# A change to a kernel

A Trainium2 kernel in Tile for eight cores. Each change is traced through the code before it is run; then its result is given, and at the end why.

## The inputs

From the reference program:

~~~python
kernel_name = 'mk_sandwich_d1_jaxref_r8_1c7572'
~~~

The reference program's inputs, by name, type and shape, before any split over the cores:

~~~text
L0_attn_hidden_states: bfloat16 [2, 1024, 128]
L0_attn_W_basis: bfloat16 [64, 128]
L0_attn_W_v: bfloat16 [128, 128]
L0_attn_b_v: bfloat16 [128]
L0_attn_W_o: bfloat16 [128, 128]
L0_attn_b_o: bfloat16 [128]
L0_ffn_gate_w: bfloat16 [64, 128]
L0_ffn_gate_bias: bfloat16 [64]
L0_ffn_Wg: bfloat16 [64, 88, 128]
L0_ffn_Wu: bfloat16 [64, 88, 128]
L0_ffn_Wd: bfloat16 [64, 128, 88]
L0_ffn_Sg: bfloat16 [176, 128]
L0_ffn_Su: bfloat16 [176, 128]
L0_ffn_Sd: bfloat16 [128, 176]
~~~

## The kernel

This version passes the check below.

~~~python
import concourse.bass as bass
from concourse import mybir
BF = mybir.dt.bfloat16
F32 = mybir.dt.float32
ACT = mybir.ActivationFunctionType
ALU = mybir.AluOpType
AX = mybir.AxisListType
NEG = -1.0e30
EPS = 1e-5
EVAC = {0, 1, 2, 6, 9, 12, 15, 18}
POOL_SU = {0, 1, 2}
POOL_R = {0, 2, 4, 6, 8, 10, 12, 14, 16, 18}
def input_shard_spec():
    return {"L0_attn_hidden_states": ("core_a", None, None)}
def kernel(tc, ins, outs):
    with tc.manual_schedule():
        _body(tc, tc.nc, ins, outs[0])
def _body(tc, nc, ins, out):
    x_d = ins["L0_attn_hidden_states"][0].rearrange("(f p n) c -> p f n c", f=2, p=128)
    wg_d = ins["L0_ffn_Wg"][:, :, :].rearrange("e i h -> (e i) h")
    wu_d = ins["L0_ffn_Wu"][:, :, :].rearrange("e i h -> (e i) h")
    wd_d = ins["L0_ffn_Wd"][:, :, :]
    with (
        tc.sbuf_pool(name="const", bufs=1) as cp,
        tc.sbuf_pool(name="work", bufs=1) as wp,
        tc.sbuf_pool(name="ffn", bufs=4) as fp,
        tc.psum_pool(name="ps", bufs=1) as ps,
    ):
        def bank(k, dt=F32, name="b"):
            return ps.tile([128, 512 if dt == F32 else 1024], dt, tag=f"b{k}", name=f"{name}_{k}")
        def wt(shape, dt, name):
            return wp.tile(shape, dt, name=name)
        def ct(shape, dt, name):
            return cp.tile(shape, dt, name=name)
        x_sb = ct([128, 2, 4, 128], BF, "x_sb")
        wb = ct([64, 128], BF, "wb")
        wo = ct([128, 128], BF, "wo")
        wv = ct([128, 128], BF, "wv")
        bv = ct([128, 1], BF, "bv")
        bo = ct([1, 128], BF, "bo")
        gw = ct([64, 128], BF, "gw")
        gb = ct([1, 64], BF, "gb")
        sd = ct([128, 176], BF, "sd")
        wgT = ct([128, 5632], BF, "wgT")
        wuT = ct([128, 5632], BF, "wuT")
        wd = ct([128, 128, 44], BF, "wd")
        sgT = ct([128, 176], BF, "sgT")
        suT = ct([128, 176], BF, "suT")
        zt = ct([128, 512], BF, "zt")
        nc.gpsimd.memset(zt[:], 0.0)
        nc.sync.dma_start(out=x_sb[:, 0], in_=x_d[:, 0])
        nc.scalar.dma_start(out=x_sb[:, 1], in_=x_d[:, 1])
        nc.sync.dma_start(out=wb[:], in_=ins["L0_attn_W_basis"][:, :])
        nc.sync.dma_start(out=wo[:], in_=ins["L0_attn_W_o"][:, :])
        nc.gpsimd.dma_start(out=wv[:], in_=ins["L0_attn_W_v"][:, :])
        nc.gpsimd.dma_start(out=bv[:], in_=ins["L0_attn_b_v"][:].rearrange("(p o) -> p o", o=1))
        nc.gpsimd.dma_start(out=bo[:], in_=ins["L0_attn_b_o"][:].rearrange("(o p) -> o p", o=1))
        nc.sync.dma_start_transpose(out=wgT[:], in_=wg_d)
        nc.sync.dma_start_transpose(out=wuT[:], in_=wu_d)
        nc.sync.dma_start(out=wd[0:128:2], in_=wd_d[:, :, 0:44])
        nc.sync.dma_start(out=wd[1:128:2], in_=wd_d[:, :, 44:88])
        nc.sync.dma_start(out=sd[:], in_=ins["L0_ffn_Sd"][:, :])
        nc.sync.dma_start_transpose(out=sgT[:], in_=ins["L0_ffn_Sg"][:, :])
        nc.sync.dma_start_transpose(out=suT[:], in_=ins["L0_ffn_Su"][:, :])
        j_ve = nc.vector.snap(nc.vector.partition_id() % 4)
        epst = ct([128, 1], F32, "epst")
        nc.vector.memset(epst[:], EPS)
        ones = ct([128, 128], BF, "ones")
        nc.vector.memset(ones[:], 1.0)
        halft = ct([128, 1], F32, "halft")
        nc.vector.memset(halft[:], 0.5)
        ones1 = ct([1, 128], BF, "ones1")
        nc.vector.memset(ones1[:], 1.0)
        vaug = ct([128, 8, 129], BF, "vaug")
        nc.vector.memset(vaug[:, :, 128:129], 1.0)
        scr = ct([128, 1], F32, "scr")
        nc.scalar.activation(scr[:], epst[:], ACT.Sqrt)
        m_ac = nc.scalar.snap((3 - nc.scalar.partition_id() % 4) * 128)
        ident = ct([128, 128], BF, "ident")
        nc.gpsimd.affine_select(
            out=ident[:], in_=ones[:], pattern=[[-1, 128]], compare_op=ALU.is_equal, fill=0.0,
            base=0, channel_multiplier=1,
        )
        wq = ct([128, 7, 128], BF, "wq")
        wk = ct([128, 7, 128], BF, "wk")
        for t, sgn in ((wq, 1), (wk, -1)):
            for a, b, base in ((0, 4, 0), (4, 7, -1)):
                nc.gpsimd.affine_select(
                    out=t[:, a:b, :], in_=zt[:, 0 : (b - a) * 128].rearrange("p (n q) -> p n q", q=128),
                    pattern=[[0, b - a], [-sgn, 128]], compare_op=ALU.is_ge, fill=NEG,
                    base=base, channel_multiplier=sgn,
                )
        wq_f = wq[:].rearrange("p n q -> p (n q)")
        wk_f = wk[:].rearrange("p n q -> p (n q)")
        mq = ct([128, 512], BF, "mq")
        mk_ = ct([128, 512], BF, "mk")
        nc.gpsimd.dma_start(out=gw[:], in_=ins["L0_ffn_gate_w"][:, :])
        nc.gpsimd.dma_start(out=gb[:], in_=ins["L0_ffn_gate_bias"][:].rearrange("(o p) -> o p", o=1))
        pw = bank(0)
        def spin(k, n=256):
            for _ in range(k):
                nc.tensor.matmul(pw[:, 0:n], lhsT=zt[:, 0:128], rhs=zt[:, 0:n], start=True, stop=True)
        spin(15)
        pA = bank(1)
        nc.tensor.matmul(pA[:, 0:128], lhsT=wb[:], rhs=wb[:], start=True, stop=True)
        pT = bank(2, BF)
        nc.tensor.transpose(pT[:, 0:128], wo[:], ident[:])
        A_sb = ct([128, 128], BF, "A_sb")
        woT = ct([128, 128], BF, "woT")
        spin(3)
        xn = ct([128, 8, 128], BF, "xn")
        xnT = ct([128, 8, 128], BF, "xnT")
        xqT = ct([128, 256], BF, "xqT")
        xnT_flat = xnT[:].rearrange("p b q -> p (b q)")
        st = [wt([128, 4, 6], F32, f"st{f}") for f in range(2)]
        mv = [wt([128, 4, 2], F32, f"mv{f}") for f in range(2)]
        sdv = [wt([128, 4], F32, f"sdv{f}") for f in range(2)]
        rs = [wt([128, 4], F32, f"rs{f}") for f in range(2)]
        nmr = [wt([128, 4], F32, f"nmr{f}") for f in range(2)]
        def stats(f, n):
            nc.vector.bn_stats(st[f][:, n, :], x_sb[:, f, n, :])
        def aggr(f, n):
            nc.vector.bn_aggr(mv[f][:, n, :], st[f][:, n, :])
        def root(f):
            nc.scalar.activation(sdv[f][:], mv[f][:, :, 1], ACT.Sqrt, bias=epst[:])
        def recip(f):
            nc.vector.reciprocal(rs[f][:], sdv[f][:])
        def negmean(f):
            nc.vector.scalar_tensor_tensor(nmr[f][:], mv[f][:, :, 0], -1.0, rs[f][:], ALU.mult, ALU.mult)
        def norm(f, n, eng):
            o, i = xn[:, f * 4 + n, :], x_sb[:, f, n, :]
            if eng is nc.scalar:
                nc.scalar.activation(o, i, ACT.Identity, scale=rs[f][:, n : n + 1], bias=nmr[f][:, n : n + 1])
            else:
                eng.tensor_scalar(o, i, mv[f][:, n, 0:1], rs[f][:, n : n + 1], ALU.subtract, ALU.mult)
        def turn(f, px):
            for n in range(4):
                nc.tensor.transpose(px[:, n * 128 : (n + 1) * 128], xn[:, f * 4 + n, :], ident[:])
        for n in range(4):
            stats(0, n)
        for n in range(4):
            aggr(0, n)
        stats(1, 0)
        stats(1, 1)
        nc.scalar.copy(mq[:], wq_f[:, bass.ds(m_ac, 512)])
        root(0)
        nc.scalar.copy(A_sb[:], pA[:, 0:128])
        nc.scalar.copy(woT[:], pT[:, 0:128])
        recip(0)
        negmean(0)
        norm(0, 3, nc.gpsimd)
        norm(0, 1, nc.vector)
        norm(0, 2, nc.vector)
        norm(0, 0, nc.scalar)
        stats(1, 2)
        stats(1, 3)
        pM = bank(3)
        nc.tensor.matmul(pM[:, 0:128], lhsT=wv[:], rhs=woT[:], start=True, stop=True)
        pB = bank(4)
        nc.tensor.matmul(pB[0:1, 0:128], lhsT=bv[:], rhs=woT[:], start=True, stop=False)
        nc.tensor.matmul(pB[0:1, 0:128], lhsT=ones1[:, 0:1], rhs=bo[:], start=False, stop=True)
        M_sb = ct([128, 128], BF, "M_sb")
        spin(2)
        px0 = bank(5, BF)
        turn(0, px0)
        pSA = bank(6)
        nc.tensor.matmul(pSA[:], lhsT=ident[:], rhs=mq[:], start=True, stop=False, skip_group_check=True)
        dst0 = xnT[:, 0:4, :].rearrange("p b c -> p (b c)")
        dst1 = xnT[:, 4:8, :].rearrange("p b c -> p (b c)")
        nc.vector.tensor_copy(xqT[:, 0:128], px0[:, bass.ds(j_ve * 128, 128)])
        nc.scalar.copy(dst0[:], px0[:, 0:512])
        for n in range(4):
            aggr(1, n)
        qT = wt([128, 256], BF, "qT")
        pQA = bank(0)
        nc.tensor.matmul(pQA[:, 0:128], lhsT=A_sb[:], rhs=xqT[:, 0:128], start=True, stop=True)
        nc.scalar.copy(qT[:, 0:128], pQA[:, 0:128])
        root(1)
        recip(1)
        negmean(1)
        norm(1, 3, nc.gpsimd)
        norm(1, 1, nc.vector)
        norm(1, 2, nc.vector)
        norm(1, 0, nc.scalar)
        nc.scalar.copy(mk_[:], wk_f[:, bass.ds(m_ac, 512)])
        nc.scalar.copy(M_sb[:], pM[:, 0:128])
        b32 = ct([1, 128], F32, "b32")
        nc.scalar.copy(b32[:], pB[0:1, 0:128])
        bhi = ct([1, 128], BF, "bhi")
        nc.gpsimd.tensor_copy(bhi[:], b32[:])
        blo = ct([1, 128], BF, "blo")
        nc.gpsimd.tensor_tensor(blo[:], b32[:], bhi[:], ALU.subtract)
        def scores_t(k, grp):
            f = 0 if grp < 2 else 1
            qh = 0 if grp == 0 else 1
            pS = bank(k)
            if grp != 1:
                nc.tensor.matmul(
                    pS[:], lhsT=ident[:], rhs=mk_[:], start=True, stop=False, skip_group_check=True
                )
            for n in range(4):
                nc.tensor.matmul(
                    pS[:, n * 128 : (n + 1) * 128], lhsT=xnT[:, f * 4 + n, :], rhs=qT[:, qh * 128 : (qh + 1) * 128],
                    start=(grp == 1 and n == 0), stop=False, skip_group_check=True,
                )
            return pS
        def probs(grp, pS):
            qh = 0 if grp == 0 else 1
            nc.tensor.matmul(
                pS[:].rearrange("p (n q) -> p n q", n=4),
                lhsT=negm[:, qh : qh + 1].to_broadcast([128, 128]),
                rhs=ident[:].unsqueeze(1).to_broadcast([128, 4, 128]),
                start=False, stop=True, skip_group_check=True,
            )
        def expo(grp, pS):
            pe = wt([128, 4, 128], BF, f"pe{grp}")
            nc.scalar.activation(pe[:].rearrange("p n q -> p (n q)"), pS[:], ACT.Exp, scale=0.125)
            return pe
        def vproj(f, pV):
            for n in range(4):
                nc.tensor.matmul(
                    pV[:, n * 128 : (n + 1) * 128], lhsT=xnT[:, f * 4 + n, :], rhs=M_sb[:],
                    start=(n == 0), stop=False, skip_group_check=True,
                )
            for k, b in enumerate((bhi, blo)):
                nc.tensor.matmul(
                    pV[:].rearrange("p (n c) -> p n c", n=4), lhsT=ones1[:],
                    rhs=b[:].unsqueeze(1).to_broadcast([1, 4, 128]),
                    start=False, stop=(k == 1), skip_group_check=True,
                )
        negm = wt([128, 2], BF, "negm")
        nc.tensor.matmul(pSA[:], lhsT=qT[:, 0:128], rhs=xnT_flat[:, 0:512], start=False, stop=True, skip_group_check=True)
        pSB1 = bank(3)
        nc.tensor.matmul(pSB1[:], lhsT=ident[:], rhs=mq[:], start=True, stop=False, skip_group_check=True)
        px1 = bank(1, BF)
        turn(1, px1)
        nc.vector.tensor_copy(xqT[:, 128:256], px1[:, bass.ds(j_ve * 128, 128)])
        nc.scalar.copy(dst1[:], px1[:, 0:512])
        pQB = bank(7)
        nc.tensor.matmul(pQB[:, 0:128], lhsT=A_sb[:], rhs=xqT[:, 128:256], start=True, stop=True)
        nc.scalar.copy(qT[:, 128:256], pQB[:, 0:128])
        nc.vector.tensor_reduce(negm[:, 0:1], pSA[:], AX.X, ALU.max, negate=True)
        pS0 = scores_t(4, 0)
        pSB0 = bank(2)
        nc.tensor.matmul(pSB0[:], lhsT=qT[:, 128:256], rhs=xnT_flat[:, 0:512], start=True, stop=True)
        nc.tensor.matmul(pSB1[:], lhsT=qT[:, 128:256], rhs=xnT_flat[:, 512:1024], start=False, stop=True, skip_group_check=True)
        mB = wt([128, 2], F32, "mB")
        nc.vector.tensor_reduce(mB[:, 0:1], pSB0[:], AX.X, ALU.max)
        nc.vector.tensor_reduce(mB[:, 1:2], pSB1[:], AX.X, ALU.max)
        nc.vector.tensor_reduce(negm[:, 1:2], mB[:], AX.X, ALU.max, negate=True)
        pV0 = bank(5)
        vproj(0, pV0)
        nc.scalar.copy(vaug[:, 0:4, 0:128], pV0[:].rearrange("p (n c) -> p n c", n=4))
        nc.scalar.activation(scr[:], epst[:], ACT.Exp)
        probs(0, pS0)
        pe0 = expo(0, pS0)
        pS1 = scores_t(0, 1)
        pS2 = scores_t(1, 2)
        pV1 = bank(6)
        vproj(1, pV1)
        nc.vector.tensor_copy(vaug[:, 4:8, 0:128], pV1[:].rearrange("p (n c) -> p n c", n=4))
        def attend(pO, srcs, k, total):
            for pe, base in srcs:
                for n in range(4):
                    nc.tensor.matmul(
                        pO[:, 0:129], lhsT=pe[:, n, :], rhs=vaug[:, base + n, :],
                        start=(k == 0), stop=(k == total - 1),
                    )
                    k += 1
        pO = [bank(5, name="pO"), None]
        probs(1, pS1)
        probs(2, pS2)
        attend(pO[0], [(pe0, 0)], 0, 4)
        pe1 = expo(1, pS1)
        pe2 = expo(2, pS2)
        nc.scalar.activation(scr[:], epst[:], ACT.Sqrt)
        pG = bank(4)
        nc.tensor.matmul(pG[:, 0:64], lhsT=ones1[:], rhs=gb[:], start=True, stop=True)
        pT2 = bank(7, BF)
        nc.tensor.transpose(pT2[:, 0:64], gw[:], ident[0:64, 0:64])
        gbias = ct([128, 64], F32, "gbias")
        gwT = ct([128, 64], BF, "gwT")
        pO[1] = bank(6, name="pO")
        attend(pO[1], [(pe1, 0)], 0, 8)
        attend(pO[1], [(pe2, 4)], 4, 8)
        SE = float(EPS ** 0.5)
        hT = ct([128, 256], BF, "hT")
        hTl = ct([128, 256], BF, "hTl")
        x1 = [wt([128, 128], F32, f"x1{b}") for b in range(2)]
        hh = [wt([128, 128], BF, f"hh{b}") for b in range(2)]
        hl = [wt([128, 128], BF, f"hl{b}") for b in range(2)]
        h32 = [wt([128, 128], F32, f"h32{b}") for b in range(2)]
        w = [wt([128, 128], F32, f"w{b}") for b in range(2)]
        cols = {}
        def col(name, b, n=1):
            if (name, b) not in cols:
                cols[name, b] = wt([128, n], F32, f"{name}{b}")
            return cols[name, b]
        def ln_a(b):
            nc.vector.tensor_scalar(col("es", b)[:], pO[b][:, 128:129], SE, 0.0, ALU.mult, ALU.add)
            nc.vector.bn_stats(col("st1", b, 6)[:], pO[b][:, 0:128])
            nc.gpsimd.tensor_tensor(col("e1", b)[:], col("es", b)[:], col("es", b)[:], ALU.mult)
            nc.vector.bn_aggr(col("mv1", b, 2)[:], col("st1", b, 6)[:])
            nc.gpsimd.tensor_tensor(col("ve1", b)[:], col("mv1", b, 2)[:, 1:2], col("e1", b)[:], ALU.add)
            if b == 0:
                nc.gpsimd.tensor_tensor(col("sd1", b)[:], col("ve1", b)[:], halft[:], ALU.pow)
            else:
                nc.scalar.activation(col("sd1", b)[:], col("mv1", b, 2)[:, 1:2], ACT.Sqrt, bias=col("e1", b)[:])
            nc.gpsimd.tensor_tensor(col("e2", b)[:], col("ve1", b)[:], epst[:], ALU.mult)
        def ln_w(b):
            xq = x_sb[:, b, bass.ds(j_ve, 1), :].rearrange("p o c -> p (o c)")
            nc.vector.scalar_tensor_tensor(w[b][:], xq, col("sd1", b)[:], pO[b][:, 0:128], ALU.mult, ALU.add)
        def ln_b(b):
            nc.vector.bn_stats(col("st2", b, 6)[:], w[b][:])
            nc.vector.bn_aggr(col("mv2", b, 2)[:], col("st2", b, 6)[:])
            nc.scalar.activation(col("sd2", b)[:], col("mv2", b, 2)[:, 1:2], ACT.Sqrt, bias=col("e2", b)[:])
        def ln_c(b):
            nc.vector.reciprocal(col("r2", b)[:], col("sd2", b)[:])
            nc.vector.tensor_scalar(
                hh[b][:], w[b][:], col("mv2", b, 2)[:, 0:1], col("r2", b)[:], ALU.subtract, ALU.mult
            )
        def ln_d(b, eng):
            eng.tensor_scalar(
                h32[b][:], w[b][:], col("mv2", b, 2)[:, 0:1], col("r2", b)[:], ALU.subtract, ALU.mult
            )
            eng.tensor_tensor(hl[b][:], h32[b][:], hh[b][:], ALU.subtract)
        def resid(b):
            nc.vector.reciprocal(col("r1", b)[:], col("sd1", b)[:])
            nc.gpsimd.tensor_scalar(
                x1[b][:], w[b][:], col("mv1", b, 2)[:, 0:1], col("r1", b)[:], ALU.subtract, ALU.mult
            )
        def flip(b, k, src, dst, eng):
            pH = bank(k, BF, "pH")
            nc.tensor.transpose(pH[:, 0:128], src[b][:], ident[:])
            d = dst[:, b * 128 : (b + 1) * 128]
            if eng is nc.scalar:
                nc.scalar.copy(d, pH[:, 0:128])
            else:
                eng.tensor_copy(d, pH[:, 0:128])
        def logits(b, k):
            sl = slice(b * 128, (b + 1) * 128)
            pL = bank(k)
            nc.tensor.matmul(pL[:, 0:64], lhsT=hT[:, sl], rhs=gwT[:], start=True, stop=False)
            nc.tensor.matmul(pL[:, 0:64], lhsT=hTl[:, sl], rhs=gwT[:], start=False, stop=True)
            nc.scalar.activation(col("th", b, 64)[:], pL[:, 0:64], ACT.Tanh, scale=0.5)
        def route(b):
            V = nc.vector
            th, sc, sf = col("th", b, 64), col("sc", b, 64), col("sf", b, 64)
            m1, sf2, m2 = col("m1", b, 8), col("sf2", b, 64), col("m2", b, 8)
            gs, t8, gm, mk = col("gs", b, 8), col("t8", b, 8), col("gm", b, 8), col("mk", b, 64)
            v8, mr, wsel, ws = col("v8", b, 8), col("mr", b, 64), col("wsel", b, 64), col("ws", b)
            yield V.scalar_tensor_tensor(sf[:], th[:], 0.5, gbias[:], ALU.mult, ALU.add)
            nc.scalar.activation(sc[:], th[:], ACT.Identity, scale=0.5, bias=halft[:])
            yield V.tensor_reduce(m1[:], sf[:].rearrange("p (g e) -> p g e", g=8), AX.X, ALU.max)
            yield V.match_replace(sf2[:], m1[:], sf[:], NEG)
            yield V.tensor_reduce(m2[:], sf2[:].rearrange("p (g e) -> p g e", g=8), AX.X, ALU.max)
            yield V.tensor_tensor(gs[:], m1[:], m2[:], ALU.add)
            yield V.max(t8[:], gs[:])
            yield V.tensor_scalar(gm[:], gs[:], t8[:, 3:4], None, ALU.is_ge)
            yield V.tensor_tensor(
                mk[:].rearrange("p (g e) -> p g e", g=8), sf[:].rearrange("p (g e) -> p g e", g=8),
                gm[:].unsqueeze(2).to_broadcast([128, 8, 8]), ALU.mult,
            )
            yield V.max(v8[:], mk[:])
            yield V.match_replace(mr[:], v8[:], mk[:], NEG)
            yield V.scalar_tensor_tensor(wsel[:], mr[:], 0.5 * NEG, sc[:], ALU.is_le, ALU.mult, accum_out=ws[:])
            yield V.tensor_scalar(ws[:], ws[:], 1e-20, None, ALU.add)
            yield V.reciprocal(ws[:], ws[:])
            rw = wt([128, 64, 2], BF, f"rw{b}")
            cols["rw", b] = rw
            yield V.tensor_scalar(
                rw[:], wsel[:].unsqueeze(2).to_broadcast([128, 64, 2]), ws[:], 2.5, ALU.mult, ALU.mult
            )
        def step(g, n=1):
            for _ in range(n):
                next(g, None)
        ln_a(0)
        ln_a(1)
        ln_w(0)
        ln_b(0)
        ln_w(1)
        ln_c(0)
        flip(0, 2, hh, hT, nc.scalar)
        ln_b(1)
        nc.scalar.activation(scr[:], epst[:], ACT.Silu)
        ln_d(0, nc.gpsimd)
        ln_c(1)
        flip(1, 3, hh, hT, nc.vector)
        nc.scalar.activation(gbias[:], pG[:, 0:64], ACT.Identity, bias=halft[:])
        nc.scalar.copy(gwT[:], pT2[:, 0:64])
        ring = [0]
        def nxt():
            k = ring[0] % 7
            ring[0] += 1
            return k
        def gate_up(u):
            pg = bank(nxt(), name="pg")
            pu = bank(nxt(), name="pu")
            rows = (128, 128) if u < 22 else (128, 48)
            for pp, wT, sT in ((pg, wgT, sgT), (pu, wuT, suT)):
                for ci in range(2):
                    lhsT = (
                        wT[:, 2 * u + ci : 5632 : 44] if u < 22 else sT[:, ci * 128 : ci * 128 + rows[ci]]
                    )
                    nc.tensor.matmul(
                        pp[0 : rows[ci], ci * 256 : (ci + 1) * 256], lhsT=lhsT, rhs=hT[:], start=True, stop=True
                    )
            s = fp.tile([128, 512], BF, name="s")
            h0 = wt([128, 512], BF, f"h0_{u}")
            if u == 22:
                todo[u] = []
                for ci in range(2):
                    r = rows[ci]
                    sl = slice(ci * 256, (ci + 1) * 256)
                    nc.scalar.activation(s[0:r, sl], pg[0:r, sl], ACT.Silu)
                    todo[u].append((nc.vector, h0[0:r, sl], s[0:r, sl], pu[0:r, sl]))
                return h0
            nc.scalar.activation(s[:], pg[:], ACT.Silu)
            if u in EVAC:
                ub = fp.tile([128, 512], BF, name="ub")
                nc.scalar.copy(ub[:], pu[:])
                todo[u] = [(nc.gpsimd if u in POOL_SU else nc.vector, h0[:], s[:], ub[:])]
            else:
                todo[u] = [(nc.vector, h0[:], s[:], pu[:])]
            return h0
        todo = {}
        def mult(u):
            for eng, o, a, b in todo.pop(u):
                eng.tensor_tensor(o, a, b, ALU.mult)
        hids = {}
        def weigh(u):
            if u == 22:
                hids[u] = h0s[u]
                return
            hids[u] = wt([128, 512], BF, f"hid_{u}")
            eng = nc.gpsimd if u in POOL_R else nc.vector
            eng.tensor_tensor(hids[u][:], h0s[u][:], R2f, ALU.mult)
        h0s = {}
        r0 = route(0)
        r1 = route(1)
        h0s[0] = gate_up(0)
        ln_d(1, nc.vector)
        flip(0, nxt(), hl, hTl, nc.vector)
        flip(1, nxt(), hl, hTl, nc.vector)
        mult(0)
        logits(0, nxt())
        logits(1, nxt())
        h0s[1] = gate_up(1)
        mult(1)
        step(r0, 1)
        step(r1, 1)
        for u in range(2, 7):
            h0s[u] = gate_up(u)
            for _ in range(3):
                step(r0)
                step(r1)
            mult(u)
        step(r0, 9)
        step(r1, 9)
        resid(0)
        resid(1)
        PRE = 7
        pR = bank(nxt())
        for b in range(2):
            nc.tensor.matmul(
                pR[:, b * 128 : (b + 1) * 128], lhsT=cols["rw", b][:].rearrange("p e f -> p (e f)"), rhs=ident[:],
                start=True, stop=True,
            )
        R2 = ct([128, 2, 256], BF, "R2")
        nc.scalar.copy(R2[:], pR[:, 0:256].unsqueeze(1).to_broadcast([128, 2, 256]))
        R2f = R2[:].rearrange("p a t -> p (a t)")
        po = bank(7, name="po")
        order = list(range(23))
        sdT = ct([128, 2, 128], BF, "sdT")
        def down(u, blks=(0, 1)):
            for blk in blks:
                for ci in range(2):
                    r = 128 if u < 22 or ci == 0 else 48
                    wap = wd[:, :, 2 * u + ci] if u < 22 else sdT[0:r, ci, :]
                    first = u == 0 and ci == 0 and blk == 0
                    last = u == 22 and ci == 1 and blk == 1
                    nc.tensor.matmul(
                        po[:, blk * 128 : (blk + 1) * 128],
                        lhsT=hids[u][0:r, ci * 256 + blk * 128 : ci * 256 + (blk + 1) * 128],
                        rhs=wap, start=first, stop=last, skip_group_check=True,
                    )
        nd = 0
        nw = 0
        for u in range(PRE, 23):
            h0s[u] = gate_up(u)
            mult(u)
            for _ in range(2):
                if nw < u:
                    weigh(nw)
                    nw += 1
            if u == 18:
                pT3 = bank(nxt(), BF)
                nc.tensor.transpose(pT3[:, 0:128], sd[:, 0:128], ident[:])
                nc.tensor.transpose(pT3[0:48, 128:256], sd[:, 128:176], ident[:])
                nc.scalar.copy(sdT[:, 0, :], pT3[:, 0:128])
                nc.scalar.copy(sdT[0:48, 1, :], pT3[0:48, 128:256])
            if u >= 12:
                k = 0
                while nd < nw - 2 and k < 3:
                    down(nd)
                    nd += 1
                    k += 1
        while nw < 23:
            weigh(nw)
            nw += 1
        for u in range(nd, 21):
            down(u)
        for blk in range(2):
            for u in range(21, 23):
                down(u, (blk,))
        ov = out[:, :, :].rearrange("b (f p n) c -> p f b (n c)", f=2, p=128)
        nc.scalar.activation(scr[:], epst[:], ACT.Sqrt)
        mine = ct([128, 2, 128], BF, "mine")
        every = ct([128, 2, 8, 128], BF, "every")
        pbs = [po[:, blk * 128 : (blk + 1) * 128] for blk in range(2)]
        y = [col("y", b, 128) for b in range(2)]
        for b in range(2):
            nc.vector.bn_stats(col("stf", b, 6)[:], pbs[b])
            nc.vector.bn_aggr(col("mvf", b, 2)[:], col("stf", b, 6)[:])
            nc.scalar.activation(col("sdf", b)[:], col("mvf", b, 2)[:, 1:2], ACT.Sqrt, bias=epst[:])
            nc.vector.tensor_scalar(y[b][:], pbs[b], col("mvf", b, 2)[:, 0:1], None, ALU.subtract)
            nc.vector.reciprocal(col("rf", b)[:], col("sdf", b)[:])
            nc.vector.scalar_tensor_tensor(mine[:, b, :], y[b][:], col("rf", b)[:], x1[b][:], ALU.mult, ALU.add)
        with tc.collective(replica_groups=[list(range(8))], shared_outs=[every[:]], sems=1) as cc:
            (recv,) = cc.sems
            cc.remote_dma_broadcast_einops(every[:], mine[:], remote_sem=recv, repeat="R p f c -> S p f R c")
            cc.wait_inc(recv, 16, acquire=[every[:]])
        for blk in range(2):
            eng = nc.sync if blk == 0 else nc.scalar
            eng.dma_start(out=ov[:, blk], in_=every[:, blk].rearrange("p (b n) c -> p b (n c)", b=2))
~~~

## The check

Each version is built for the chip and then run in the instruction-level simulator with its race detector on. The run must end, and the outputs must be finite and agree with the reference within bounds. A version can fail by a data race, a semaphore race, a deadlock, NaN or inf, wrong values, a read of memory that it has not written, or a refusal by the build. The simulator fills memory that was never written with NaN and refuses most reads of bytes that still belong to an earlier tile. Tile gives a tile its slot at its first write; tiles of one tag take their slots in the order in which the code first writes them, while other ready work may be reordered; a deadlock over slots is found when the kernel is built. The race detector takes semaphore waits and drains, with what follows from them, as order. Queue order serves between TensorE's matmuls and transposes, except in the row-tile case below; on another engine it does not order a compute instruction's write after an earlier compute instruction's read, whatever the distance. It also counts as data races, when nothing orders them, two engines on one PSUM bank and 32-partition quadrant, reads included; two matmuls from different row tiles of one tiling mode into one bank and quadrant; and two Pool instructions in which different Q7 cores both read or both write the same 16 partitions, the cores being counted from each operand's start partition. A wait on an engine's compute instruction covers its earlier compute instructions. Most reads of SBUF or PSUM bytes last written under another tensor's name are refused, padding included.

## Change 1, to the kernel above

~~~diff
--- before.py
+++ after.py
@@ -7,8 +7,8 @@
 AX = mybir.AxisListType
 NEG = -1.0e30
 EPS = 1e-5
-EVAC = {0, 1, 2, 6, 9, 12, 15, 18}
-POOL_SU = {0, 1, 2}
+EVAC = {0, 1, 2, 3, 4, 7, 10, 13, 16, 19}
+POOL_SU = {0, 1, 3}
 POOL_R = {0, 2, 4, 6, 8, 10, 12, 14, 16, 18}
 def input_shard_spec():
     return {"L0_attn_hidden_states": ("core_a", None, None)}
@@ -46,7 +46,7 @@
         wd = ct([128, 128, 44], BF, "wd")
         sgT = ct([128, 176], BF, "sgT")
         suT = ct([128, 176], BF, "suT")
-        zt = ct([128, 512], BF, "zt")
+        zt = ct([128, 256], BF, "zt")
         nc.gpsimd.memset(zt[:], 0.0)
         nc.sync.dma_start(out=x_sb[:, 0], in_=x_d[:, 0])
         nc.scalar.dma_start(out=x_sb[:, 1], in_=x_d[:, 1])
@@ -86,7 +86,7 @@
         for t, sgn in ((wq, 1), (wk, -1)):
             for a, b, base in ((0, 4, 0), (4, 7, -1)):
                 nc.gpsimd.affine_select(
-                    out=t[:, a:b, :], in_=zt[:, 0 : (b - a) * 128].rearrange("p (n q) -> p n q", q=128),
+                    out=t[:, a:b, :], in_=zt[:, 0:128].unsqueeze(1).to_broadcast([128, b - a, 128]),
                     pattern=[[0, b - a], [-sgn, 128]], compare_op=ALU.is_ge, fill=NEG,
                     base=base, channel_multiplier=sgn,
                 )
@@ -94,12 +94,10 @@
         wk_f = wk[:].rearrange("p n q -> p (n q)")
         mq = ct([128, 512], BF, "mq")
         mk_ = ct([128, 512], BF, "mk")
-        nc.gpsimd.dma_start(out=gw[:], in_=ins["L0_ffn_gate_w"][:, :])
-        nc.gpsimd.dma_start(out=gb[:], in_=ins["L0_ffn_gate_bias"][:].rearrange("(o p) -> o p", o=1))
-        pw = bank(0)
+        pws = [bank(0)]
         def spin(k, n=256):
             for _ in range(k):
-                nc.tensor.matmul(pw[:, 0:n], lhsT=zt[:, 0:128], rhs=zt[:, 0:n], start=True, stop=True)
+                nc.tensor.matmul(pws[0][:, 0:n], lhsT=zt[:, 0:128], rhs=zt[:, 0:n], start=True, stop=True)
         spin(15)
         pA = bank(1)
         nc.tensor.matmul(pA[:, 0:128], lhsT=wb[:], rhs=wb[:], start=True, stop=True)
@@ -107,7 +105,7 @@
         nc.tensor.transpose(pT[:, 0:128], wo[:], ident[:])
         A_sb = ct([128, 128], BF, "A_sb")
         woT = ct([128, 128], BF, "woT")
-        spin(3)
+        spin(4)
         xn = ct([128, 8, 128], BF, "xn")
         xnT = ct([128, 8, 128], BF, "xnT")
         xqT = ct([128, 256], BF, "xqT")
@@ -136,60 +134,51 @@
         def turn(f, px):
             for n in range(4):
                 nc.tensor.transpose(px[:, n * 128 : (n + 1) * 128], xn[:, f * 4 + n, :], ident[:])
+        dst0 = xnT[:, 0:4, :].rearrange("p b c -> p (b c)")
+        dst1 = xnT[:, 4:8, :].rearrange("p b c -> p (b c)")
+        qT = wt([128, 256], BF, "qT")
+        M_sb = ct([128, 128], BF, "M_sb")
+        bbc = ct([128, 128], F32, "bbc")
         for n in range(4):
             stats(0, n)
         for n in range(4):
             aggr(0, n)
+        root(0)
         stats(1, 0)
+        recip(0)
         stats(1, 1)
-        nc.scalar.copy(mq[:], wq_f[:, bass.ds(m_ac, 512)])
-        root(0)
-        nc.scalar.copy(A_sb[:], pA[:, 0:128])
-        nc.scalar.copy(woT[:], pT[:, 0:128])
-        recip(0)
         negmean(0)
-        norm(0, 3, nc.gpsimd)
         norm(0, 1, nc.vector)
         norm(0, 2, nc.vector)
-        norm(0, 0, nc.scalar)
         stats(1, 2)
         stats(1, 3)
-        pM = bank(3)
-        nc.tensor.matmul(pM[:, 0:128], lhsT=wv[:], rhs=woT[:], start=True, stop=True)
-        pB = bank(4)
-        nc.tensor.matmul(pB[0:1, 0:128], lhsT=bv[:], rhs=woT[:], start=True, stop=False)
-        nc.tensor.matmul(pB[0:1, 0:128], lhsT=ones1[:, 0:1], rhs=bo[:], start=False, stop=True)
-        M_sb = ct([128, 128], BF, "M_sb")
-        spin(2)
+        nc.scalar.copy(mq[:], wq_f[:, bass.ds(m_ac, 512)])
+        norm(0, 0, nc.scalar)
+        norm(0, 3, nc.gpsimd)
+        nc.scalar.copy(woT[:], pT[:, 0:128])
+        nc.scalar.copy(A_sb[:], pA[:, 0:128])
         px0 = bank(5, BF)
         turn(0, px0)
         pSA = bank(6)
         nc.tensor.matmul(pSA[:], lhsT=ident[:], rhs=mq[:], start=True, stop=False, skip_group_check=True)
-        dst0 = xnT[:, 0:4, :].rearrange("p b c -> p (b c)")
-        dst1 = xnT[:, 4:8, :].rearrange("p b c -> p (b c)")
         nc.vector.tensor_copy(xqT[:, 0:128], px0[:, bass.ds(j_ve * 128, 128)])
-        nc.scalar.copy(dst0[:], px0[:, 0:512])
         for n in range(4):
             aggr(1, n)
-        qT = wt([128, 256], BF, "qT")
-        pQA = bank(0)
+        nc.scalar.copy(dst0[:], px0[:, 0:512])
+        pQA = bank(3)
         nc.tensor.matmul(pQA[:, 0:128], lhsT=A_sb[:], rhs=xqT[:, 0:128], start=True, stop=True)
-        nc.scalar.copy(qT[:, 0:128], pQA[:, 0:128])
+        nc.vector.tensor_copy(qT[:, 0:128], pQA[:, 0:128])
         root(1)
+        pM = bank(4)
+        nc.tensor.matmul(pM[:, 0:128], lhsT=wv[:], rhs=woT[:], start=True, stop=True)
+        spin(2)
+        nc.scalar.copy(M_sb[:], pM[:, 0:128])
         recip(1)
         negmean(1)
         norm(1, 3, nc.gpsimd)
         norm(1, 1, nc.vector)
         norm(1, 2, nc.vector)
         norm(1, 0, nc.scalar)
-        nc.scalar.copy(mk_[:], wk_f[:, bass.ds(m_ac, 512)])
-        nc.scalar.copy(M_sb[:], pM[:, 0:128])
-        b32 = ct([1, 128], F32, "b32")
-        nc.scalar.copy(b32[:], pB[0:1, 0:128])
-        bhi = ct([1, 128], BF, "bhi")
-        nc.gpsimd.tensor_copy(bhi[:], b32[:])
-        blo = ct([1, 128], BF, "blo")
-        nc.gpsimd.tensor_tensor(blo[:], b32[:], bhi[:], ALU.subtract)
         def scores_t(k, grp):
             f = 0 if grp < 2 else 1
             qh = 0 if grp == 0 else 1
@@ -220,18 +209,23 @@
             for n in range(4):
                 nc.tensor.matmul(
                     pV[:, n * 128 : (n + 1) * 128], lhsT=xnT[:, f * 4 + n, :], rhs=M_sb[:],
-                    start=(n == 0), stop=False, skip_group_check=True,
+                    start=(n == 0), stop=(n == 3), skip_group_check=True,
                 )
-            for k, b in enumerate((bhi, blo)):
-                nc.tensor.matmul(
-                    pV[:].rearrange("p (n c) -> p n c", n=4), lhsT=ones1[:],
-                    rhs=b[:].unsqueeze(1).to_broadcast([1, 4, 128]),
-                    start=False, stop=(k == 1), skip_group_check=True,
-                )
+        def values(f, pV):
+            nc.vector.tensor_tensor(
+                vaug[:, f * 4 : f * 4 + 4, 0:128], pV[:].rearrange("p (n c) -> p n c", n=4),
+                bbc[:].unsqueeze(1).to_broadcast([128, 4, 128]), ALU.add,
+            )
         negm = wt([128, 2], BF, "negm")
         nc.tensor.matmul(pSA[:], lhsT=qT[:, 0:128], rhs=xnT_flat[:, 0:512], start=False, stop=True, skip_group_check=True)
         pSB1 = bank(3)
         nc.tensor.matmul(pSB1[:], lhsT=ident[:], rhs=mq[:], start=True, stop=False, skip_group_check=True)
+        pB = bank(2)
+        nc.tensor.matmul(pB[:, 0:128], lhsT=bv[:].to_broadcast([128, 128]), rhs=woT[:], start=True, stop=False)
+        nc.tensor.matmul(pB[:, 0:128], lhsT=ones1[:], rhs=bo[:], start=False, stop=True)
+        pV0 = bank(5)
+        vproj(0, pV0)
+        spin(3)
         px1 = bank(1, BF)
         turn(1, px1)
         nc.vector.tensor_copy(xqT[:, 128:256], px1[:, bass.ds(j_ve * 128, 128)])
@@ -240,7 +234,10 @@
         nc.tensor.matmul(pQB[:, 0:128], lhsT=A_sb[:], rhs=xqT[:, 128:256], start=True, stop=True)
         nc.scalar.copy(qT[:, 128:256], pQB[:, 0:128])
         nc.vector.tensor_reduce(negm[:, 0:1], pSA[:], AX.X, ALU.max, negate=True)
-        pS0 = scores_t(4, 0)
+        nc.scalar.copy(bbc[:], pB[:, 0:128])
+        nc.scalar.copy(mk_[:], wk_f[:, bass.ds(m_ac, 512)])
+        nc.scalar.activation(scr[:], epst[:], ACT.Exp)
+        spin(2)
         pSB0 = bank(2)
         nc.tensor.matmul(pSB0[:], lhsT=qT[:, 128:256], rhs=xnT_flat[:, 0:512], start=True, stop=True)
         nc.tensor.matmul(pSB1[:], lhsT=qT[:, 128:256], rhs=xnT_flat[:, 512:1024], start=False, stop=True, skip_group_check=True)
@@ -248,17 +245,15 @@
         nc.vector.tensor_reduce(mB[:, 0:1], pSB0[:], AX.X, ALU.max)
         nc.vector.tensor_reduce(mB[:, 1:2], pSB1[:], AX.X, ALU.max)
         nc.vector.tensor_reduce(negm[:, 1:2], mB[:], AX.X, ALU.max, negate=True)
-        pV0 = bank(5)
-        vproj(0, pV0)
-        nc.scalar.copy(vaug[:, 0:4, 0:128], pV0[:].rearrange("p (n c) -> p n c", n=4))
-        nc.scalar.activation(scr[:], epst[:], ACT.Exp)
+        pS0 = scores_t(4, 0)
         probs(0, pS0)
         pe0 = expo(0, pS0)
+        values(0, pV0)
         pS1 = scores_t(0, 1)
         pS2 = scores_t(1, 2)
         pV1 = bank(6)
         vproj(1, pV1)
-        nc.vector.tensor_copy(vaug[:, 4:8, 0:128], pV1[:].rearrange("p (n c) -> p n c", n=4))
+        values(1, pV1)
         def attend(pO, srcs, k, total):
             for pe, base in srcs:
                 for n in range(4):
@@ -274,12 +269,8 @@
         pe1 = expo(1, pS1)
         pe2 = expo(2, pS2)
         nc.scalar.activation(scr[:], epst[:], ACT.Sqrt)
-        pG = bank(4)
-        nc.tensor.matmul(pG[:, 0:64], lhsT=ones1[:], rhs=gb[:], start=True, stop=True)
-        pT2 = bank(7, BF)
-        nc.tensor.transpose(pT2[:, 0:64], gw[:], ident[0:64, 0:64])
-        gbias = ct([128, 64], F32, "gbias")
-        gwT = ct([128, 64], BF, "gwT")
+        nc.gpsimd.dma_start(out=gw[:], in_=ins["L0_ffn_gate_w"][:, :])
+        nc.gpsimd.dma_start(out=gb[:], in_=ins["L0_ffn_gate_bias"][:].rearrange("(o p) -> o p", o=1))
         pO[1] = bank(6, name="pO")
         attend(pO[1], [(pe1, 0)], 0, 8)
         attend(pO[1], [(pe2, 4)], 4, 8)
@@ -296,10 +287,15 @@
             if (name, b) not in cols:
                 cols[name, b] = wt([128, n], F32, f"{name}{b}")
             return cols[name, b]
+        xqs = [x_sb[:, b, bass.ds(j_ve, 1), :].rearrange("p o c -> p (o c)") for b in range(2)]
         def ln_a(b):
-            nc.vector.tensor_scalar(col("es", b)[:], pO[b][:, 128:129], SE, 0.0, ALU.mult, ALU.add)
+            if b == 0:
+                nc.vector.tensor_scalar(col("es", b)[:], pO[b][:, 128:129], SE, 0.0, ALU.mult, ALU.add)
+            else:
+                nc.scalar.activation(col("e1", b)[:], pO[b][:, 128:129], ACT.Square, scale=SE)
             nc.vector.bn_stats(col("st1", b, 6)[:], pO[b][:, 0:128])
-            nc.gpsimd.tensor_tensor(col("e1", b)[:], col("es", b)[:], col("es", b)[:], ALU.mult)
+            if b == 0:
+                nc.gpsimd.tensor_tensor(col("e1", b)[:], col("es", b)[:], col("es", b)[:], ALU.mult)
             nc.vector.bn_aggr(col("mv1", b, 2)[:], col("st1", b, 6)[:])
             nc.gpsimd.tensor_tensor(col("ve1", b)[:], col("mv1", b, 2)[:, 1:2], col("e1", b)[:], ALU.add)
             if b == 0:
@@ -308,14 +304,15 @@
                 nc.scalar.activation(col("sd1", b)[:], col("mv1", b, 2)[:, 1:2], ACT.Sqrt, bias=col("e1", b)[:])
             nc.gpsimd.tensor_tensor(col("e2", b)[:], col("ve1", b)[:], epst[:], ALU.mult)
         def ln_w(b):
-            xq = x_sb[:, b, bass.ds(j_ve, 1), :].rearrange("p o c -> p (o c)")
-            nc.vector.scalar_tensor_tensor(w[b][:], xq, col("sd1", b)[:], pO[b][:, 0:128], ALU.mult, ALU.add)
-        def ln_b(b):
+            nc.vector.scalar_tensor_tensor(w[b][:], xqs[b], col("sd1", b)[:], pO[b][:, 0:128], ALU.mult, ALU.add)
+        def ln_s(b):
             nc.vector.bn_stats(col("st2", b, 6)[:], w[b][:])
+        def ln_g(b):
             nc.vector.bn_aggr(col("mv2", b, 2)[:], col("st2", b, 6)[:])
             nc.scalar.activation(col("sd2", b)[:], col("mv2", b, 2)[:, 1:2], ACT.Sqrt, bias=col("e2", b)[:])
-        def ln_c(b):
+        def ln_r(b):
             nc.vector.reciprocal(col("r2", b)[:], col("sd2", b)[:])
+        def ln_h(b):
             nc.vector.tensor_scalar(
                 hh[b][:], w[b][:], col("mv2", b, 2)[:, 0:1], col("r2", b)[:], ALU.subtract, ALU.mult
             )
@@ -329,20 +326,11 @@
             nc.gpsimd.tensor_scalar(
                 x1[b][:], w[b][:], col("mv1", b, 2)[:, 0:1], col("r1", b)[:], ALU.subtract, ALU.mult
             )
-        def flip(b, k, src, dst, eng):
+        def flip(k, src, dst):
             pH = bank(k, BF, "pH")
-            nc.tensor.transpose(pH[:, 0:128], src[b][:], ident[:])
-            d = dst[:, b * 128 : (b + 1) * 128]
-            if eng is nc.scalar:
-                nc.scalar.copy(d, pH[:, 0:128])
-            else:
-                eng.tensor_copy(d, pH[:, 0:128])
-        def logits(b, k):
-            sl = slice(b * 128, (b + 1) * 128)
-            pL = bank(k)
-            nc.tensor.matmul(pL[:, 0:64], lhsT=hT[:, sl], rhs=gwT[:], start=True, stop=False)
-            nc.tensor.matmul(pL[:, 0:64], lhsT=hTl[:, sl], rhs=gwT[:], start=False, stop=True)
-            nc.scalar.activation(col("th", b, 64)[:], pL[:, 0:64], ACT.Tanh, scale=0.5)
+            for b in range(2):
+                nc.tensor.transpose(pH[:, b * 128 : (b + 1) * 128], src[b][:], ident[:])
+            nc.vector.tensor_copy(dst[:], pH[:, 0:256])
         def route(b):
             V = nc.vector
             th, sc, sf = col("th", b, 64), col("sc", b, 64), col("sf", b, 64)
@@ -371,23 +359,34 @@
             yield V.tensor_scalar(
                 rw[:], wsel[:].unsqueeze(2).to_broadcast([128, 64, 2]), ws[:], 2.5, ALU.mult, ALU.mult
             )
+        def logits(b, k):
+            sl = slice(b * 128, (b + 1) * 128)
+            pL = bank(k)
+            nc.tensor.matmul(pL[:, 0:64], lhsT=hT[:, sl], rhs=gwT[:], start=True, stop=False)
+            nc.tensor.matmul(pL[:, 0:64], lhsT=hTl[:, sl], rhs=gwT[:], start=False, stop=True)
+            nc.scalar.activation(col("th", b, 64)[:], pL[:, 0:64], ACT.Tanh, scale=0.5)
         def step(g, n=1):
             for _ in range(n):
                 next(g, None)
+        gbias = ct([128, 64], F32, "gbias")
+        gwT = ct([128, 64], BF, "gwT")
         ln_a(0)
         ln_a(1)
         ln_w(0)
-        ln_b(0)
         ln_w(1)
-        ln_c(0)
-        flip(0, 2, hh, hT, nc.scalar)
-        ln_b(1)
+        ln_s(0)
+        ln_s(1)
+        ln_g(0)
+        ln_g(1)
         nc.scalar.activation(scr[:], epst[:], ACT.Silu)
+        ln_r(0)
+        ln_r(1)
+        ln_h(0)
+        ln_h(1)
         ln_d(0, nc.gpsimd)
-        ln_c(1)
-        flip(1, 3, hh, hT, nc.vector)
-        nc.scalar.activation(gbias[:], pG[:, 0:64], ACT.Identity, bias=halft[:])
-        nc.scalar.copy(gwT[:], pT2[:, 0:64])
+        pws[0] = bank(7)
+        spin(4)
+        flip(2, hh, hT)
         ring = [0]
         def nxt():
             k = ring[0] % 7
@@ -440,8 +439,13 @@
         r1 = route(1)
         h0s[0] = gate_up(0)
         ln_d(1, nc.vector)
-        flip(0, nxt(), hl, hTl, nc.vector)
-        flip(1, nxt(), hl, hTl, nc.vector)
+        pG = bank(nxt())
+        nc.tensor.matmul(pG[:, 0:64], lhsT=ones1[:], rhs=gb[:], start=True, stop=True)
+        nc.scalar.activation(gbias[:], pG[:, 0:64], ACT.Identity, bias=halft[:])
+        pT2 = bank(nxt(), BF)
+        nc.tensor.transpose(pT2[:, 0:64], gw[:], ident[0:64, 0:64])
+        nc.vector.tensor_copy(gwT[:], pT2[:, 0:64])
+        flip(nxt(), hl, hTl)
         mult(0)
         logits(0, nxt())
         logits(1, nxt())
@@ -449,7 +453,7 @@
         mult(1)
         step(r0, 1)
         step(r1, 1)
-        for u in range(2, 7):
+        for u in range(2, 6):
             h0s[u] = gate_up(u)
             for _ in range(3):
                 step(r0)
@@ -459,7 +463,7 @@
         step(r1, 9)
         resid(0)
         resid(1)
-        PRE = 7
+        PRE = 6
         pR = bank(nxt())
         for b in range(2):
             nc.tensor.matmul(
~~~

### Trace

1. The hunks in order.
 - `EVAC` and `POOL_SU` get new sets.
 - `zt` shrinks to [128, 256], and `affine_select` reads a broadcast of `zt[:, 0:128]`.
 - The `gw`/`gb` DMAs move late. `pw` becomes `pws[0]`; the spin counts change.
 - The front end is reordered: `pQA` goes to bank 3, `pM` to bank 4, and the first `qT` copy to vector. `b32`, `bhi` and `blo` go; `bbc` comes.
 - `vproj` loses its bias matmuls, and `values` adds `bbc`. `pB` becomes 128 rows on bank 2; `vproj(0)` on bank 5 moves ahead of `turn(1)`.
 - `scores_t(4, 0)` moves after the maxima. `pG` and `pT2` move onto the ring.
 - `ln_a(1)` uses `ACT.Square`, and `xqs` is hoisted. `ln_b`/`ln_c` are split, `flip` handles both blocks, and bank 7 gets a spin.
 - The early loop ends at 6, and `PRE = 6`.

2. `POOL_SU = {0, 1, 3}`: does Pool ever read PSUM? `(nc.gpsimd if u in POOL_SU else nc.vector, h0[:], s[:], ub[:])` is reached only for `u in EVAC`. All of 0, 1 and 3 are in it, so Pool gets `ub` in SBUF. The Trainium skill's PSUM page bars GpSimd from PSUM, and nothing here asks for it. `ub` and `s` have four slots, and each `mult(u)` precedes `gate_up(u+1)`, so no slot waits for a later reader.

3. Is anything read from `zt` past column 255? `spin` uses n=256 and `lhsT=zt[:, 0:128]`; `affine_select` reads 128 columns with step 0 over b-a = 4 or 3. Shapes [128,4,128] and [128,3,128] match `t[:, a:b, :]`. A repeated source is an ordinary element step of 0 along the partition, and the values are all zero as before. In bounds.

4. Who writes `gw` and `gb` before their readers? The DMAs are issued after `expo(2, pS2)`. Readers are `rhs=gb[:]` for `pG` and `transpose(pT2[:, 0:64], gw[:], ...)`, both after `gate_up(0)`. Each reader follows its writer in the code, and Tile makes the semaphore.

5. Banks 0 to 3 in code order.
 - Bank 0: spins 15, 4, 2, 3, 2, the last before `pSB0`; then `pS1`. No use of the first `pws[0]` follows `pS1`, because `pws[0] = bank(7)` is set before `spin(4)`.
 - Bank 1: `pA`, read into `A_sb`; `px1`, read by vector and scalar; `pS2`.
 - Bank 2: `pT`, read into `woT`; `pB`, read by `nc.scalar.copy(bbc[:], pB[:, 0:128])`; `pSB0` only after that line; then `flip(2, hh, hT)`, after the `mB` reduce.
 - Bank 3: `pQA`, read by the vector copy to `qT`; then `pSB1`.
 Every last reader stands before the next tile's first write, so no slot cycle forms here.

6. Banks 4 to 7.
 - Bank 4: `pM`, read into `M_sb`; `pS0`.
 - Bank 5: `px0`, read into `xqT` and `dst0`; `pV0`, read by `values(0, pV0)`; `pO[0]` after it.
 - Bank 6: `pSA`, read by the `negm` reduce; `pV1`; `pO[1]`.
 - Bank 7: `pQB`; the four spins; `po`.
 `pV0` is held long, from before `turn(1)` to after `expo(0)`, but no tile on bank 5 comes between. Closed.

7. Ring: `gate_up(0)` takes 0,1; `pG` 2; `pT2` 3; `flip` 4; logits 5,6; `gate_up(1)` 0,1; u=2 takes 2,3; u=3 4,5; u=4 6,0; u=5 1,2; `pR` 3; u=6 4,5. Bank 2 held `pH` of `hh`, read into `hT`, which `gate_up(0)` needs before `pG`. Banks 5 and 6 held `pO`, whose last reads are `ln_w(0)` and `ln_w(1)`, long before the logits. All are released in time.

8. Is the bias still right? `bv[:].to_broadcast([128, 128])` as stationary gives every output row sum over k of bv[k]·woT[k,n]; `ones1` with `bo` adds bo[n] to every row. Start True then False on the same 128 columns accumulates. `bbc` is fp32 and fully written. `values` broadcasts it over four blocks; both inputs and `vaug[:, f*4:f*4+4, 0:128]` are [128,4,128]. Only `pV` is PSUM, within the one-PSUM-input rule. The ones column 128 is untouched. The value matches the old hi/lo sum, rounded to bf16 once.

9. `vproj` has `start=(n == 0)`, `stop=(n == 3)`. By the Trainium skill's PSUM page the first matmul clears the bank's bits, so n=1..3 overwrite their own columns. The stop flag has no hardware effect, and `skip_group_check=True` is kept. Nothing stale is added.

10. Attention order: `mk_` is copied before `scores_t(4, 0)`; `negm` column 0 is written before `probs(0)`. `values(0)` precedes `attend(pO[0], ...)` and `values(1)` precedes `attend(..., [(pe2, 4)], ...)`. `vproj(0)` needs `dst0` and `M_sb`, both copied earlier.

11. `ln_a(1)`: Square with `scale=SE` gives EPS·d², the old `e1`. Does scalar reading `pO[1][:, 128:129]` collide with vector's `bn_stats`? Both read one bank, but they are on one tile, and Tile orders two engines on one bank of a tensor. `sd1` and `ve1` read `e1` after it in the code. `col("es", 1)` has no remaining reader.

12. `ln_r` precedes `ln_h` and `ln_d`; `ln_g` precedes `ln_r`. The new `flip` transposes both blocks into columns 0:256 and copies exactly those. `hl[0]` comes from Pool and `hl[1]` from vector's `ln_d(1)`, both before the second flip. `xqs` uses `j_ve` only on vector.

13. Does routing finish within fewer trips? `route` yields 14 times. Steps: 1, then 3 for each u=2..5, making 13, then 9 more with `next(g, None)`. Both run out, so `cols["rw", b]` exists before `pR`. `gbias`, `gwT` and `th` are written before `step(r0, 1)`.

14. The main loop from 6: u=6 weighs 0,1; u=10 ends at nw=10; u=11 at 11; u=12 at 12; u=22 at 22. Downs: nd=3 at u=12, 12 at u=15, 14 at u=16, 20 at u=22. Then `weigh(22)`, `down(20)`, and 21 and 22 by block. `h0s[6]` now comes from this loop, with `mult(6)` before `weigh(6)` at u=9. `sdT` is ready at u=18. Each index is done once.

15. Weighing: no fault has appeared. Space shrinks, since `zt`, `b32`, `bhi` and `blo` give back more than `bbc` takes. The riskiest new access is `pSB0` taking bank 2 from `pB`, closed by the `bbc` copy before it; next is the two-engine read of `pO[1]`, closed by Tile's bank ordering. The remaining doubt is builder acceptance of the step-0 `affine_select` input. The forecast is a pass.

Verdict before the run: it passes the check (chance of passing: 88 in 100).

### Result

The version passed the check.

## Why change 1 passed

A near version deadlocked:

~~~text
concourse.bass_interp.DeadlockException: Deadlock detected!
Tile b_0_312 (needed by I-313, InstMatmult from kernel.py::191) is waiting for a slot of tag 'b0' of pool 'ps' (bufs=1); all of that tag's slots are held by b_0_172.
If the tiles on a line above must be live at the same time, raise bufs= for their tag or give some of them another tag.
Core 0, ins I-314, InstMatmult from kernel.py::191 deadlocked waiting for instruction I-313, InstMatmult from kernel.py::191 to start in instruction I-314
Core 0, ins I-315, InstMatmult from kernel.py::191 deadlocked waiting for instruction I-314, InstMatmult from kernel.py::191 to start in instruction I-315
[cut]
~~~

From that version to this one:

~~~diff
--- before.py
+++ after.py
@@ -95,8 +95,8 @@
         mq = ct([128, 512], BF, "mq")
         mk_ = ct([128, 512], BF, "mk")
-        pw = bank(0)
+        pws = [bank(0)]
         def spin(k, n=256):
             for _ in range(k):
-                nc.tensor.matmul(pw[:, 0:n], lhsT=zt[:, 0:128], rhs=zt[:, 0:n], start=True, stop=True)
+                nc.tensor.matmul(pws[0][:, 0:n], lhsT=zt[:, 0:128], rhs=zt[:, 0:n], start=True, stop=True)
         spin(15)
         pA = bank(1)
@@ -144,4 +144,5 @@
         for n in range(4):
             aggr(0, n)
+        root(0)
         stats(1, 0)
         recip(0)
@@ -152,5 +153,4 @@
         stats(1, 2)
         stats(1, 3)
-        root(0)
         nc.scalar.copy(mq[:], wq_f[:, bass.ds(m_ac, 512)])
         norm(0, 0, nc.scalar)
@@ -385,4 +385,5 @@
         ln_h(1)
         ln_d(0, nc.gpsimd)
+        pws[0] = bank(7)
         spin(4)
         flip(2, hh, hT)
~~~

The risk lies in bank 0, which has one slot (`bufs=1`). The early spins and `pS1 = scores_t(0, 1)` both need it. In the passing version `pws[0] = bank(7)` stands before the late `spin(4)`, so the last matmul on the first spin tile is the `spin(2)` ahead of `pSB0`. That tile can be released before the first matmul of `pS1`.

The near version kept `pw = bank(0)` for every spin, the late `spin(4)` included. That tile was therefore live until after `ln_d(0, nc.gpsimd)`, while `pS1` sits earlier on the TensorE queue. The message says `b_0_312`, needed by I-313, waits for tag `b0`, held by `b_0_172`. Counted in the printed code, line 191 is the matmul in the loop of `scores_t`, and the only call of it on bank 0 is `scores_t(0, 1)`, so the waiter is `pS1`; the only bank 0 tile before it is the spin tile, so that is the holder. I-314 waits for I-313 to start, and I-315 for I-314; the printed lines do not reach the late spins.

The deciding rule comes from the message: a tile of a tag whose slots are all held waits. The code supplies the cycle, since the holder's last writer is queued behind the waiter. On bank 7 the late spins follow `pQB`, already copied to `qT`, and precede `po`, so no such loop forms. The diff's other difference, `root(0)` moved ahead of `recip(0)`, touches no bank 0 tile: in the near version `recip(0)` reads `sdv[0]` before `root(0)` has written it, a separate fault that the printed message does not report.

On a chip. No chip run of this version is shown, and a pass in the simulator leaves that open.

The trace in hindsight. The forecast was right. Step 5 decided it: it listed the bank 0 spins as 15, 4, 2, 3, 2, placed `pS1` after them, and noted that `pws[0] = bank(7)` is set before `spin(4)`. Step 6 then put the four late spins on bank 7 between `pQB` and `po`. The recounts hold: 14 yields against 13 steps plus 9, the ring positions through u=6, and downs reaching 3, 12, 14 and 20. Step 15 ranked the handover of bank 2 as riskiest, whereas the near version broke on bank 0. The pass settles the open doubt whether the builder accepts the step-0 `affine_select` input.

To carry over. When filler matmuls that share one PSUM tile are added later in the code and `tc.manual_schedule()` keeps TensorE in code order, check whether another tile of the same one-slot tag is first written between the old last use and the new one; if so, give the late matmuls a tile on a bank free at that point, or, as the message says, raise `bufs=` for the tag or give one of the tiles another tag.
